# A change to a kernel

A Trainium2 kernel in raw Bass for eight cores. Each change is traced through the code before it is run; then its result is given, and at the end why.

## The inputs

From the reference program:

~~~python
kernel_name = 'mk_macaron_d1_jaxref_1024_02a5f0'
def setup_inputs(seed: int = 0):
    np.random.seed(seed)
    _w = jnp.asarray
    def _L0_attn_setup():
        import jax, jax.numpy as jnp
        import numpy as np
        D_MODEL = 1024
        N_HEADS = 16
        HEAD_DIM = D_MODEL // N_HEADS
        key = jax.random.key(seed)
        ks = jax.random.split(key, 9)
        B, T = (2, 2048)
        s = 1.0 / np.sqrt(D_MODEL)
        x = jax.random.normal(ks[0], (B, T, D_MODEL), dtype=jnp.float32)
        Wq = jax.random.uniform(ks[1], (D_MODEL, D_MODEL), jnp.float32, -s, s)
        bq = jax.random.uniform(ks[2], (D_MODEL,), jnp.float32, -s, s)
        Wk = jax.random.uniform(ks[3], (D_MODEL, D_MODEL), jnp.float32, -s, s)
        bk = jax.random.uniform(ks[4], (D_MODEL,), jnp.float32, -s, s)
        Wv = jax.random.uniform(ks[5], (D_MODEL, D_MODEL), jnp.float32, -s, s)
        bv = jax.random.uniform(ks[6], (D_MODEL,), jnp.float32, -s, s)
        Wp = jax.random.uniform(ks[7], (D_MODEL, D_MODEL), jnp.float32, -s, s)
        bp = jax.random.uniform(ks[8], (D_MODEL,), jnp.float32, -s, s)
        return {'x': x, 'Wq': Wq, 'bq': bq, 'Wk': Wk, 'bk': bk, 'Wv': Wv, 'bv': bv, 'Wp': Wp, 'bp': bp}
    _L0_attn_in = _L0_attn_setup()
    def _L0_ffn_setup():
        import jax, jax.numpy as jnp
        import numpy as np
        E = 8
        K = 2
        D = 1024
        B, N = (4, 4096)
        DC = 512
        key = jax.random.key(seed)
        ks = jax.random.split(key, 6)
        x = jax.random.normal(ks[0], (B, N, D), jnp.float32)
        cond = jax.random.normal(ks[1], (B, N, DC), jnp.float32)
        mask = jnp.ones((B, N), jnp.float32)
        W_shared = jax.random.normal(ks[2], (D, D), jnp.float32) * 0.02
        W_expert = jax.random.normal(ks[3], (D, D), jnp.float32) * 0.02
        W_gate = jax.random.normal(ks[4], (D, E - 1), jnp.float32) * 0.02
        bias = jnp.zeros((D,), jnp.float32)
        return dict(x=x, cond=cond, mask=mask, W_shared=W_shared, W_expert=W_expert, W_gate=W_gate, bias=bias)
    _L0_ffn_in = _L0_ffn_setup()
    _d = {
        "L0_attn_x": _L0_attn_in["x"],
        "L0_attn_Wq": _L0_attn_in["Wq"],
        "L0_attn_bq": _L0_attn_in["bq"],
        "L0_attn_Wk": _L0_attn_in["Wk"],
        "L0_attn_bk": _L0_attn_in["bk"],
        "L0_attn_Wv": _L0_attn_in["Wv"],
        "L0_attn_bv": _L0_attn_in["bv"],
        "L0_attn_Wp": _L0_attn_in["Wp"],
        "L0_attn_bp": _L0_attn_in["bp"],
        "L0_ffn_cond": _L0_ffn_in["cond"],
        "L0_ffn_mask": _L0_ffn_in["mask"],
        "L0_ffn_W_shared": _L0_ffn_in["W_shared"],
        "L0_ffn_W_expert": _L0_ffn_in["W_expert"],
        "L0_ffn_W_gate": _L0_ffn_in["W_gate"],
        "L0_ffn_bias": _L0_ffn_in["bias"],
    }
    _x0 = _d["L0_attn_x"]
    _d["L0_attn_x"] = jax.random.normal(jax.random.fold_in(jax.random.key(seed), 1), (16, 2048, 1024), dtype=_x0.dtype)
    del _x0
    return _d
~~~

## The kernel

This version passes the check below. Parts that the changes do not touch are left out, as marked.

~~~python
import contextlib
import numpy as np
import concourse.bass as bass
import concourse.mybir as mybir
from concourse.bass_utils import run_bass_kernel_spmd
F32 = mybir.dt.float32
BF16 = mybir.dt.bfloat16
AF = mybir.ActivationFunctionType
ALU = mybir.AluOpType
AX = mybir.AxisListType
D = 1024
SEQ = 2048
NSEQ = 2
NCHUNK = 8
NTILE = 32
DCN = 8
HPN = 8
EPS = 1e-5
SCALE = 0.125
BOUND = -0.55 * SCALE
# ... lines 21 to 26 left out
QUADS = [(i // 4, i % 4, hp, j, i * HPN + hp) for i in range(NCHUNK) for hp in range(HPN)
         for j in range(0, 4 * (i % 4) + 4, 2)]
NQUAD = len(QUADS)
NUNIT = NCHUNK * HPN
START = [0] * (NUNIT + 1)
DIAG = [0] * (NQUAD + 1)
# ... lines 33 to 39 stand in the diff
    _size = 512 + 1024 * (_u // HPN % 4 + 1)
    _best = None
    for _pos in [RING - _size, 0] + [e for _, e in LOC[-4:]]:
        if _pos + _size <= RING:
            _v = max([-1, _u - 4] + PRED[-1:] + [v for v in range(_u) if LOC[v][0] < _pos + _size and _pos < LOC[v][1]])
# ... lines 45 to 47 left out
    PRED.append(_best[0])
def is_end(k):
    return 0 <= k < NQUAD and k + 1 == START[QUADS[k][4] + 1]
def is_diag(k):
    return 0 <= k < NQUAD and DIAG[k + 1] > DIAG[k]
def k_off(c, j):
    return max(0, j - 4 * c) * 128
WSLOT = [j % 14 for j in range(32)] + [4, 5, 6, 7, 8, 9, 0, 1] + [7, 8, 9, 8, 9, 9, 14, 15]
WUSE = [sum(WSLOT[i] == WSLOT[j] for i in range(j)) for j in range(48)]
# ... lines 57 to 70 left out
def a_order():
    o = [("ld", n) for n in range(4)] + [("bl", 0)] + [("wl", j) for j in range(8)]
    o += [("ld", n) for n in range(4, 8)] + [("wl", j) for j in range(8, 14)]
    cast = list(range(16, 40))
# ... lines 75 to 199 left out
def c_order():
    o = []
    for i in range(NCHUNK):
        fs = ffn_order(1, i - 1) if i else []
        if i < 7:
# ... lines 205 to 208 left out
            if i == 1:
                first = [[("r", 2, 0)]] + [[("a", 2, n), ("xf", 2, n), ("t", 2, n)] for n in range(4)]
                first += [[], [("ga", 1, 0)], [("gb", 1, 0)]]
            else:
                first = [[], [("ga", 1, i - 1)], [("gb", 1, i - 1)]] if i else []
# ... lines 214 to 228 left out
        else:
            o += [("ga", 1, 6), ("gb", 1, 6)]
            half = fs.index(("f", 1, 25, 0))
# ... lines 232 to 245 left out
            o += [("t", 2, 31), ("ga", 1, 7)]
            o += [("gb", 1, 7)] + ffn_order(1, 7)
    return o
HEAVY = ("q", "k", "v", "f", "p")
DIRECT = NUNIT - 2
def loaded_by(i):
    return min(HPN * i + HPN, DIRECT) - 1
def step_cols(k):
# ... lines 254 to 355 stand in the diff
            u = stores.pop(0)[0]
            out.append(("os", u))
            stored.add(u)
# ... lines 359 to 369 stand in the diff
SHARED = {}
EARLY = [0] * 8
_uses = [0] * 8
# ... lines 373 to 391 stand in the diff
for _e in ORDER:
    if _e[0] == "a":
        XNUSE[_e] = len(XNUSE)
XNENTRY = {v: k for k, v in XNUSE.items()}
TDMA = {}
for _e in ORDER:
    if by_dma(_e):
        _m = XNUSE[("a",) + _e[1:]] % NXN
        TDMA[_e] = (_m, 1 + sum(v[0] == _m for v in TDMA.values()))
RCOUNT = {}
_n = [0, 0, 0]
for _e in ORDER:
    if _e[0] in ("r", "rt"):
        _n[_e[1]] += 1
        for _t in range(4) if _e[0] == "r" else [_e[2]]:
            RCOUNT[_e[1], 4 * _e[2] + _t if _e[0] == "r" else _t] = _n[_e[1]]
def x_home(n):
    return (n, 0) if n < 8 else ((n - 8) % NXA, (n - 8) // NXA + 1)
def qk_n(i, hp, is_k):
    return 16 * i + 8 * is_k + hp
def build_program():
# ... lines 413 to 428 left out
    qd = nc.dram_tensor("qd", [NSEQ, HPN, 128, SEQ], BF16, kind="Internal").ap()
# ... lines 430 to 432 left out
    with contextlib.ExitStack() as st:
        def sb(name, shape, dt):
            return st.enter_context(nc.sbuf_tensor(name, shape, dt))
        def sem(name):
            return st.enter_context(nc.semaphore(name))
        WF = sb("WF", [128, DCN, D], BF16)
        WP = sb("WP", [128, DCN, D], BF16)
        WQKV = sb("WQKV", [128, 3, DCN, D], BF16)
        WGT = sb("WGT", [128, DCN, 7], BF16)
        WGS = sb("WGS", [128, DCN, 7], F32)
        BQ = sb("BQ", [128, DCN], F32)
        BK = sb("BK", [128, DCN], F32)
# ... lines 445 to 450 left out
        SEL = sb("SEL", [128, 2, 128], BF16)
# ... lines 452 to 455 left out
        DSB = sb("DSB", [128, 2, 512], BF16)
# ... lines 457 to 461 left out
        XT2 = sb("XT2", [128, 2, DCN, 512], BF16)
# ... lines 463 to 468 left out
        RS = sb("RS", [128, 3, 2, 4], F32)
# ... lines 470 to 483 left out
        MB = sb("MB", [128, NCHUNK, 4, 2], F32)
        PS = st.enter_context(nc.psum_tensor("PS", [128, 8, 512], F32))
        S_BANK, O_BANK, D_BANK = 0, 4, 5
# ... lines 487 to 504 left out
        def xt(l, i):
            if l == 0 and i != 1:
                return XT1[:, :, :]
            return XT2[:, i % 2, :, :]
# ... lines 509 to 513 left out
        def otc(i):
            return XT1[:, :, :] if i % 2 == 0 else WQKV[:, 0, :, 0:512]
# ... lines 516 to 521 left out
        def ptile(k):
            if k % 3 < 2:
                return PT[:, k % 3, :, :]
            return ATT[:, RING:RING + 2048].rearrange("p (a f) -> p a f", a=4)
# ... lines 526 to 530 left out
        def sbank(e):
            return PS[:, SHARED[e][0], :]
# ... lines 533 to 539 left out
        d_x1 = [sem("d_x1%d" % i) for i in range(8)]
# ... lines 541 to 546 left out
        d_os = [sem("d_os%d" % i) for i in range(2)]
        d_ol = [sem("d_ol%d" % i) for i in range(2)]
        p_sh = [sem("p_sh%d" % i) for i in range(8)]
# ... lines 550 to 555 stand in the diff
        v_s = [sem("v_stats%d" % l) for l in range(3)]
        v_a = [sem("v_apply%d" % l) for l in range(3)]
        v_mk = sem("v_mask")
# ... lines 559 to 562 left out
        a_wc = sem("a_wcast")
        a_br = sem("a_brow")
        a_r = [sem("a_rstd%d" % l) for l in range(3)]
# ... lines 566 to 571 stand in the diff
        g_wc = sem("g_wcast")
        def filled(e, entry):
            b, m = SHARED[entry]
            e.wait_ge(p_sh[b], m + 1)
        def read_out(e, entry):
            b, m = SHARED[entry]
            e.wait_ge(r_sh[b], m + 1)
        def transposed(e, entry):
            if entry in TDMA:
                b, m = TDMA[entry]
                e.wait_ge(d_t[b], 16 * m)
            else:
                read_out(e, entry)
        def was_filled(instr, entry):
            instr.then_inc(p_sh[SHARED[entry][0]], 1)
        def was_read(instr, entry):
            instr.then_inc(r_sh[SHARED[entry][0]], 1)
# ... lines 589 to 600 left out
        def summed(e, j):
            e.wait_ge(v_ws, j + 1 - 2 * (j > 5) - (j - 3) * (3 < j < 6))
            if j > 3:
                e.wait_ge(g_ws, min(2, j - 3))
# ... lines 605 to 612 left out
        def cast(e, j):
            m = sum(p <= j for p in ON_POOL)
            if j - 15 - m:
                e.wait_ge(a_wc, j - 15 - m)
            if m:
                e.wait_ge(g_wc, m)
        def cast_piece(e, j, copy):
            w, dc = divmod(j - 16, 8)
# ... lines 621 to 625 left out
        def normalised_tile(e, entry):
# ... lines 627 to 629 left out
            if n and (entry in ON_ACT) != (("a", l, n - 1) in ON_ACT):
                e.wait_ge(v_a[l], n)
# ... lines 632 to 638 left out
        def store_qk(e, en):
            i, hp = en[1], en[2]
# ... lines 641 to 645 left out
        def store_v(e, en):
# ... lines 647 to 649 left out
            e.dma_start(out=vd[m // 16, :, :, m % 16, :].rearrange("h p f -> p h f"),
                        in_=VST[:, m % NVT, :].rearrange("p (h f) -> p h f", h=HPN)).then_inc(d_v[m % NVT], 16)
        def gpsimd_program(e):
# ... lines 653 to 680 left out
            for en in ORDER:
                if en[0] == "xf":
# ... lines 683 to 685 left out
                    e.wait_ge(v_a[l], m + 1)
# ... lines 687 to 709 left out
                elif en[0] == "bc":
# ... lines 711 to 721 left out
                    m.then_inc(g_ot, 1)
        G_CONST = 16
        def sync_program(e):
            for en in ORDER:
                if en[0] == "wl" and en[1] < 48:
# ... lines 727 to 730 left out
                    else:
                        dc = j % 8
# ... lines 733 to 735 left out
                    if j >= 46:
                        e.wait_ge(d_x1[j - 46], 16 * (x_home(j - 20)[1] + 1))
                        e.wait_ge(v_a[1], j - 19)
# ... lines 739 to 743 left out
                elif en[0] == "ld":
                    m = en[1]
                    b, use = x_home(m)
                    if use:
                        e.wait_ge(d_x1[b], 16 * use)
                        e.wait_ge(v_a[1], (m - 8 if use == 1 else m - NXA) + 1)
                    e.dma_start(out=xtile(0, m), in_=x_in[m * 128:(m + 1) * 128, :]).then_inc(d_xa[b], 16)
                elif en[0] == "sx":
# ... lines 752 to 754 left out
                    if l == 0:
                        e.dma_start(out=x1d[m], in_=xtile(0, m)).then_inc(d_x1[x_home(m)[0]], 16)
# ... lines 757 to 763 left out
                elif en[0] == "al":
                    u = en[1]
                    i, hp = divmod(u, HPN)
                    s, c = divmod(i, 4)
                    if hp == 0:
                        last = qk_n(i, HPN - 1, 1)
                        for b in range(NQK):
                            e.wait_ge(d_qk[b], 16 * ((last - b) // NQK + 1))
# ... lines 772 to 775 left out
                    if PRED[u] >= 0:
                        e.wait_ge(p_pv, START[PRED[u] + 1])
                    w = (c + 1) * 512
                    e.dma_start(out=qtile(u), in_=qd[s, hp, :, c * 512:w]).then_inc(d_al[u % 4], 16)
                    e.dma_start(out=ktile(u), in_=kd[s, hp, :, 0:w]).then_inc(d_al[u % 4], 16)
                    e.dma_start(out=vtile(u).rearrange("p (j f) -> p j f", f=128),
                                in_=vd[s, hp, :, 0:4 * c + 4, :]).then_inc(d_al[u % 4], 16)
                elif en[0] == "t" and en in TDMA:
                    l, n = en[1], en[2]
                    x = old_tile_free(e, en)
                    e.wait_ge(v_a[l], n + 1)
                    e.dma_start_transpose(out=x, in_=XN[:, XNUSE[("a", l, n)] % NXN, :]).then_inc(
                        d_t[TDMA[en][0]], 16)
                elif en[0] == "os" and en[1] < DIRECT:
                    u = en[1]
                    e.wait_ge(g_ot, u + 1)
                    e.dma_start(out=od[u // HPN, u % HPN], in_=OTT[:, u % 2, :]).then_inc(d_os[u % 2], 16)
                elif en[0] == "ol":
# ... lines 794 to 802 left out
                    e.dma_start(out=otc(i)[:, 0:hps, :],
                                in_=od[i, 0:hps].rearrange("h p f -> p h f")).then_inc(d_ol[i % 2], 16)
                elif en[0] == "xl":
                    m = en[1]
                    b, use = x_home(m)
                    e.wait_ge(d_x1[b], 16 * (use + 1))
                    if m < 2:
                        cast(e, 46 + m)
                    if m < NXA:
                        e.wait_ge(d_x1[m], 16 * 5)
                        e.wait_ge(v_a[1], NTILE)
                    elif m < NXC:
                        filled(e, ("v", NTILE - 1, 1))
# ... lines 816 to 818 left out
            for b in range(NXC):
                e.wait_ge(d_o[b], 16 * ((NTILE - 1 - b) // NXC + 1))
        def tensor_program(e):
            e.wait_ge(g_c, G_CONST)
            after = set()
            def bank_free(en):
                b, m = SHARED[en]
                if m:
                    e.wait_ge(r_sh[b], m)
                if en in ATTENDED and b < S_BANK + 4 and b not in after:
                    e.wait_ge(a_ex, 2 * NQUAD)
                elif en in ATTENDED and b in (O_BANK, D_BANK) and b not in after:
# ... lines 831 to 854 stand in the diff
                vv = vtile(u)
                e.wait_ge(a_ex, 2 * k + 2)
                if is_diag(k):
                    e.wait_ge(v_mk, DIAG[k + 1])
                if j == 0:
                    if u:
                        e.wait_ge(v_oe, u)
                    else:
                        e.wait_ge(r_sh[O_BANK], EARLY[O_BANK])
                for m in range(2):
                    off = k_off(c, j + m)
                    v = (j + m) * 128
                    for g in range(4):
                        e.matmul(PS[32 * g:32 * g + 32, O_BANK, off:512],
                                 vv[:, v + 32 * g:v + 32 * g + 32], ptile(k)[:, 2 * m + g // 2, off:512],
                                 start=(j + m == 0), stop=(j + m == end))
                for m in range(2):
                    off = k_off(c, j + m)
                    for h in range(2):
                        g = 2 * h + (m if c else 0)
                        i = e.matmul(PS[32 * g:32 * g + 32, D_BANK, off:512], ONES[:, 0:32],
                                     ptile(k)[:, 2 * m + h, off:512],
                                     start=(j == 0 and (m == 0 or c > 0)),
# ... lines 878 to 938 stand in the diff
                    r = XNUSE[("a", l, n)] % NXN
                    bank_free(en)
                    e.wait_ge(v_a[l], n + 1)
                    pv = sbank(en).bitcast(BF16)
                    for dc in range(DCN):
                        i = e.transpose(pv[:, dc * 128:(dc + 1) * 128],
                                        XN[:, r, dc * 128:(dc + 1) * 128], IDE[:, :])
                    was_filled(i, en)
                elif kind == "bb":
                    r, h = en[1], en[2]
                    bank_free(en)
                    e.wait_ge(a_br, r + 1)
                    was_filled(e.matmul(sbank(en), ONES[0:1, :], CASTS[r][:, h * 512:(h + 1) * 512],
                                        start=True, stop=True), en)
                elif kind == "ga":
                    l, i = en[1], en[2]
                    x = xt(2 * l, i)
                    bank_free(en)
                    if l == 0 and i == 0:
                        e.wait_ge(v_c, 2)
                    for t in range(4):
                        transposed(e, ("t", 2 * l, 4 * i + t))
                        for dc in range(DCN):
                            m = e.matmul(sbank(en)[:, t * 8:t * 8 + 7], x[:, dc, t * 128:(t + 1) * 128],
                                         WGT[:, dc, :], start=(dc == 0),
                                         stop=(dc == DCN - 1))
                    was_filled(m, en)
                elif kind == "n":
                    w, i = en[1], en[2]
                    bank_free(en)
                    e.wait_ge(g_sq, 16 * i + 8 * w + 8)
                    for hp in range(HPN):
                        a, b = hp % 4, hp // 4
                        m = e.matmul(sbank(en)[32 * a:32 * a + 32, :], BD[:, b, :], SQ[:, hp, :],
                                     start=(b == 0), stop=(b == 1))
                    was_filled(m, en)
                elif kind == "b2":
                    s = en[1]
                    bank_free(en)
                    e.wait_ge(v_dg, s + 1)
# ... lines 979 to 988 stand in the diff
                nonlocal nch
                instr.then_inc(v_ch, 1)
                nch += 1
                e.wait_ge(v_ch, nch)
            def half_stats(l, n, h):
                i, t = divmod(n, 4)
                b = n % 8
                m = e.bn_stats(BNS[:, b, 6 * h:6 * h + 6], xtile(l, n)[:, h * 512:(h + 1) * 512])
                if h:
                    step(m)
                    e.bn_aggr(MV[:, l, i % 2, t, :], BNS[:, b, :]).then_inc(v_s[l], 1)
            e.memset(PS[:, D_BANK, :], 0.0).then_inc(v_c, 1)
            for en in ORDER:
                kind = en[0]
                if kind == "st":
                    n = en[1]
                    e.wait_ge(d_xa[x_home(n)[0]], 16 * (x_home(n)[1] + 1))
                    half_stats(0, n, 0)
                    half_stats(0, n, 1)
                elif kind == "bc0":
                    e.wait_ge(d_g, 16)
                    e.tensor_copy(WGT[:, :, :], WGS[:, :, :]).then_inc(v_c, 1)
# ... lines 1011 to 1016 stand in the diff
                    filled(e, en)
                    x = old_tile_free(e, en)
                    was_read(e.tensor_copy(x, sbank(en).bitcast(BF16).rearrange("p (c f) -> p c f", c=DCN)), en)
                elif kind == "a" and en not in ON_ACT:
                    l, n = en[1], en[2]
                    i, t = divmod(n, 4)
                    xn = normalised_tile(e, en)
                    e.tensor_scalar(xn, xtile(l, n), MV[:, l, i % 2, t, 0:1],
                                    RS[:, l, i % 2, t:t + 1], ALU.subtract, ALU.mult).then_inc(v_a[l], 1)
                elif kind == "ga":
                    l, i = en[1], en[2]
                    filled(e, en)
                    g = sbank(en)[:, 0:32].rearrange("p (t g) -> p t g", g=8)[:, :, 0:7]
                    step(e.tensor_reduce(GM[:, :], g, axis=AX.X, op=ALU.max))
                    i = e.tensor_tensor(GD[:, :, 0:7], g, GM[:, :].unsqueeze(2).broadcast_to([128, 4, 7]),
                                        ALU.subtract)
                    was_read(i, en)
                elif kind == "gb":
# ... lines 1035 to 1037 left out
                    step(m)
                    step(e.tensor_tensor(GT[:, :], G8[:, :, 0:1].rearrange("p t o -> p (t o)"),
                                         G8[:, :, 1:2].rearrange("p t o -> p (t o)"), ALU.add))
                    step(e.reciprocal(GR[:, :], GT[:, :]))
                    step(e.scalar_tensor_tensor(GW[:, :, :], G8[:, :, 0:2], 0.5,
                                                GR[:, :].unsqueeze(2).broadcast_to([128, 4, 2]),
                                                ALU.mult, ALU.mult))
                    step(e.tensor_reduce(GG[:, en[2] % 2, :], GW[:, :, :], axis=AX.X, op=ALU.add))
                elif kind == "f":
                    l, n, h = en[1], en[2], en[3]
                    x = xtile(2 * l, n)[:, h * 512:(h + 1) * 512]
                    filled(e, en)
# ... lines 1050 to 1058 stand in the diff
                    if m == 0:
                        e.wait_ge(d_b, 16 * 4)
                    if m >= NQK:
                        e.wait_ge(d_qk[m % NQK], 16 * (m // NQK))
                        e.wait_ge(g_sq, m - NQK + 1)
                    filled(e, en)
                    bias = BQ if kind == "q" else BK
                    was_read(e.tensor_scalar(QKS[:, m % NQK, :], sbank(en), bias[:, hp:hp + 1], None, ALU.add), en)
                elif kind == "v":
# ... lines 1068 to 1070 left out
                    if n == 2 and h == 0:
                        read_out(e, ("bb", 2, 1))
                    if n == 0:
                        read_out(e, ("bb", 1, h))
                    filled(e, en)
                    was_read(e.tensor_tensor(VST[:, n % NVT, h * 512:(h + 1) * 512], sbank(en),
                                             BV[:, h * 512:(h + 1) * 512], ALU.add), en)
# ... lines 1078 to 1081 left out
                elif kind == "b1":
                    i = en[1]
                    read_out(e, ("n", 1, i))
                    step(e.tensor_reduce(NM[:, :], NQN[:, 1, i // 4 * 4:i + 1], axis=AX.X, op=ALU.max))
                    step(e.tensor_scalar(NV[:, :], NQN[:, 0, i:i + 1], NM[:, 0:1], BOUND, ALU.add, ALU.mult))
                    e.tensor_scalar(DG[:, :], IDE[:, :], NV[:, 0:1], None, ALU.mult).then_inc(v_dg, 1)
                elif kind == "b2":
                    filled(e, en)
                    i = e.tensor_reduce(MB[:, en[1], :, :],
                                        sbank(en)[:, 0:128].rearrange("p (a r) -> p a r", r=32)[:, :, 0:4].rearrange(
                                            "p a (b h) -> p a b h", h=2), axis=AX.X, op=ALU.min)
                    was_read(i, en)
                elif kind == "mk":
                    k = en[1]
                    c, j = QUADS[k][1], QUADS[k][3]
                    e.wait_ge(a_ex, 2 * k + 2)
                    p = diagonal(ptile(k), k_off(c, j))
                    tri = TRI[:, :].unsqueeze(1).unsqueeze(1).broadcast_to([128, 2, 2, 128])
                    e.tensor_tensor(p, p, tri, ALU.mult).then_inc(v_mk, 1)
                elif kind == "oe":
                    u = en[1]
# ... lines 1103 to 1109 stand in the diff
                    n, h = en[1], en[2]
                    x = xtile(2, n)[:, h * 512:(h + 1) * 512]
# ... lines 1112 to 1119 stand in the diff
                kind = en[0]
                if kind == "bl":
                    e.dma_start(out=ROWS[0], in_=b_f).then_inc(d_f, 16)
                    e.dma_start(out=WGS[:, :, :], in_=wg).then_inc(d_g, 16)
# ... lines 1124 to 1127 left out
                elif kind == "br":
# ... lines 1129 to 1132 left out
                    else:
                        e.wait_ge(d_f, 16)
                        e.activation(CASTS[0], ROWS[0], AF.Copy, scale=0.5).then_inc(a_br, 1)
                elif kind == "bb":
                    r, h = en[1], en[2]
                    filled(e, en)
# ... lines 1139 to 1143 left out
                elif en in ON_ACT:
# ... lines 1145 to 1147 left out
                    e.activation(xn, xtile(l, n), AF.Identity, bias=NMR[:, t:t + 1],
                                 scale=RS[:, l, i % 2, t:t + 1]).then_inc(v_a[l], 1)
# ... lines 1150 to 1155 left out
                elif kind == "r":
                    l, i = en[1], en[2]
                    e.wait_ge(v_s[l], 4 * i + 4)
                    e.activation(LV[:, l, :], MV[:, l, i % 2, :, 1:2].rearrange("p t o -> p (t o)"),
                                 AF.Ln, bias=EPSC).then_inc(a_ch, 1)
                    nch += 1
                    e.wait_ge(a_ch, nch)
                    e.activation(RS[:, l, i % 2, :], LV[:, l, :], AF.Exp, scale=-0.5).then_inc(a_r[l], 1)
                elif kind == "rt":
                    l, n = en[1], en[2]
                    i, t = divmod(n, 4)
                    e.wait_ge(v_s[l], n + 1)
                    e.activation(LV[:, l, t:t + 1], MV[:, l, i % 2, t, 1:2],
                                 AF.Ln, bias=EPSC).then_inc(a_ch, 1)
                    nch += 1
                    norm = ("a", l, n) in ON_ACT
                    if norm:
                        e.activation(NGM[:, t:t + 1], MV[:, l, i % 2, t, 0:1], AF.Copy, scale=-1.0).then_inc(a_ch, 1)
                        nch += 1
                    e.wait_ge(a_ch, nch)
                    e.activation(RS[:, l, i % 2, t:t + 1], LV[:, l, t:t + 1], AF.Exp, scale=-0.5).then_inc(a_r[l], 1)
                    if norm:
                        e.wait_ge(a_r[l], RCOUNT[l, n])
                        e.activation(NMR[:, t:t + 1], NGM[:, t:t + 1], AF.Copy,
                                     scale=RS[:, l, i % 2, t:t + 1]).then_inc(a_ch, 1)
                        nch += 1
                        e.wait_ge(a_ch, nch)
# ... lines 1183 to 1213 stand in the diff
            block.tensor(tensor_program)
            block.vector(vector_program)
            block.scalar(scalar_program)
            block.sync(sync_program)
# ... lines 1218 to 1252 left out
~~~

## The check

Each version is built for the chip and then run in the instruction-level simulator with its race detector on. The run must end, and the outputs must be finite and agree with the reference within bounds. A version can fail by a data race, a semaphore race, a deadlock, NaN or inf, wrong values, a read of memory that it has not written, or a refusal by the build. The simulator fills memory that was never written with NaN and refuses most reads of bytes that still belong to an earlier tile. The race detector takes semaphore waits and drains, with what follows from them, as order. Queue order serves between TensorE's matmuls and transposes, except in the row-tile case below; on another engine it does not order a compute instruction's write after an earlier compute instruction's read, whatever the distance. It also counts as data races, when nothing orders them, two engines on one PSUM bank and 32-partition quadrant, reads included; two matmuls from different row tiles of one tiling mode into one bank and quadrant; and two Pool instructions in which different Q7 cores both read or both write the same 16 partitions, the cores being counted from each operand's start partition. A wait on an engine's compute instruction covers its earlier compute instructions. Most reads of SBUF or PSUM bytes last written under another tensor's name are refused, padding included.

## Change 1, to the kernel above

~~~diff
--- before.py
+++ after.py
@@ -33,7 +33,7 @@
 for _k, _q in enumerate(QUADS):
     START[_q[4] + 1] = _k + 1
     DIAG[_k + 1] = DIAG[_k] + (_q[3] >= 4 * _q[1])
-LAG = 2
+NPT = 3
 RING = 10240
 LOC, PRED = [], []
 for _u in range(NUNIT):
@@ -254,102 +254,58 @@
     c, j = QUADS[k][1], QUADS[k][3]
     return [512 - k_off(c, j + m) for m in range(2)]
 def valued(k):
-    if k >= NQUAD:
-        return [k - LAG]
-    m = k - START[QUADS[k][4]]
-    if m < 2:
-        return [k - LAG] if k >= LAG else []
-    return [] if m % 2 else [k - LAG, k - LAG + 1]
+    return [k - 2, k - 1] if k >= 2 else []
 def scalar_work(k):
     w = sum(250 + 1.68 * n for n in step_cols(k)) if k < NQUAD else 0
-    return w + 1230 * is_end(k - LAG - 1)
+    return w + 1230 * is_end(k)
 def tensor_work(k):
-    n = 0.42 * sum(step_cols(k)) if k < NQUAD else 0
-    v = valued(k)
-    return 240 + n + 120 * bool(v) + 0.62 * sum(sum(step_cols(q)) for q in v)
+    return 190 + 1.05 * sum(step_cols(k)) if k < NQUAD else 0
 MATMUL = 213
 NDC = 8
+def follow(e):
+    if e[0] == "f" and e[1] == 0 and e[2] >= 8:
+        return [("hs", 1, e[2], e[3])]
+    if e[0] == "p":
+        return [("hs", 2, e[1], e[2])]
+    return []
+def feeds(light, e):
+    if light[0] == "ol":
+        return e[0] == "p" and e[1] // 4 == light[1]
+    if light[0] != "t":
+        return False
+    if e[0] == "f":
+        return light[1] == 2 * e[1] and light[2] == e[2]
+    return e[0] in ("q", "k", "v") and light[1] == 1 and light[2] // 4 == (e[1] // 4 if e[0] == "v" else e[1])
 def make_order():
     other = a_order() + c_order()
+    heavy = [e[0] in HEAVY for e in other]
+    first = other.index(("v", 3, 1))
+    last = len(other)
+    left = LEFT
+    while left:
+        last -= 1
+        left -= heavy[last]
+    total = sum(heavy[first + 1:last])
+    ready = [sum(heavy[first + 1:other.index(("v", 4 * i + 3, 1)) + 1]) + 6 for i in range(NCHUNK)]
     out = []
-    k = avail = before = loaded = 0
+    pos = k = avail = before = loaded = ended = p = hold = wait = pend = 0
+    credit = 0.0
     stored = set()
+    ends, stores = [], []
+    split = None
     def loads():
         nonlocal loaded
-        while loaded < NUNIT and START[loaded + 1] <= avail and START[PRED[loaded] + 1] <= max(0, k - LAG):
+        while loaded < NUNIT and START[loaded + 1] <= avail and PRED[loaded] < ended:
             out.append(("al", loaded))
             loaded += 1
-    heavy = [e[0] in HEAVY for e in other]
-    first = other.index(("v", 3, 1))
-    end = len(other) - 1
-    left = 26
-    while left:
-        left -= heavy[end]
-        end -= 1
-    total = sum(heavy[first + 1:end + 1])
-    ready = [sum(heavy[first + 1:other.index(("v", 4 * i + 3, 1)) + 1]) + 6 for i in range(NCHUNK)]
-    elapsed = need = 0
-    ends, stores = [], []
-    p = hold = wait = pend = 0
-    def step():
-        nonlocal k, elapsed, need
-        out.append(("qd", k))
-        v = k - LAG
-        if is_end(v):
-            out.append(("oe", QUADS[v][4]))
-            ends.append(QUADS[v][4])
-        if is_diag(k - 1):
-            out.append(("mk", k - 1))
-        elapsed = tensor_work(k) + min(max(0, elapsed - need), 500)
-        need = 2500
-        if k < NQUAD:
-            slow = 0
-            for i in range(QUADS[k][4] // HPN, NCHUNK):
-                until = ready[i + 1] if i + 1 < NCHUNK else total
-                todo = range(k, START[HPN * (i + 1)])
-                ahead = max(1, until - p) * NDC * MATMUL + sum(tensor_work(q) for q in todo)
-                slow = max(slow, ahead / sum(scalar_work(q) for q in todo))
-            need = scalar_work(k) * slow
-        k += 1
-        loads()
-    def spread():
-        u = ends.pop(0)
-        out.append(("bc", u))
-        stores.append([u, 2])
-    for n, e in enumerate(other):
-        if e[0] == "ol":
-            while loaded_by(e[1]) not in stored:
-                if ends:
-                    spread()
-                elif stores:
-                    u = stores.pop(0)[0]
-                    out.append(("os", u))
-                    stored.add(u)
-                else:
-                    step()
-        if e[0] == "pt" or not heavy[n]:
-            out.append(e)
-            continue
-        if n > first:
-            p += 1
-            hold -= 1
-            wait -= 1
-            if wait == 0:
-                avail = pend
-                loads()
-            for m in range(NDC):
-                free = NQUAD <= k < NQUAD + LAG or k < avail and (hold < 0 or k < before)
-                if ends:
-                    if not m and elapsed >= 2400 and (not free or elapsed + 4 * MATMUL >= need):
-                        spread()
-                        if free:
-                            step()
-                elif free and elapsed >= need and m not in (1, NDC - 1):
-                    if m:
-                        out.append(("pt", e, m))
-                    step()
-                elapsed += MATMUL
-        out.append(e)
+    def counted(e):
+        nonlocal p, hold, wait, avail, pend, before
+        p += 1
+        hold -= 1
+        wait -= 1
+        if wait == 0:
+            avail = pend
+            loads()
         for s in stores:
             s[1] -= 1
         while stores and stores[0][1] <= 0:
@@ -359,11 +315,122 @@
         if e[0] == "v" and e[1] % 4 == 3 and e[2] == 1:
             pend, wait = START[HPN * (e[1] // 4) + HPN], 2 if e[1] > 3 else 5
             hold, before = wait + 4, START[HPN * (e[1] // 4)]
-    while ends or stores:
-        if ends:
-            spread()
-        out.append(("os", stores.pop(0)[0]))
+    def single():
+        nonlocal pos
+        e = other[pos]
+        pos += 1
+        out.append(e)
+        out.extend(follow(e))
+        if pos > first:
+            counted(e)
+    def pair():
+        n = pos + 1
+        while n < last and not heavy[n]:
+            n += 1
+        if n >= last or any(feeds(t, other[n]) for t in other[pos + 1:n]):
+            return None
+        return other[pos], other[pos + 1:n], other[n]
+    def free():
+        return k == NQUAD or k < avail and (hold < 0 or k < before)
+    def spread():
+        while ends:
+            u = ends.pop(0)
+            out.append(("bc", u))
+            stores.append([u, 4])
+    def cycle(half):
+        nonlocal k, pos, split, ended
+        if is_diag(k - 2):
+            out.append(("mk", k - 2))
+        out.append(("sc", k - 1, 0))
+        now = split
+        if not now:
+            now = pair()
+            out.append(("half", now[0], now[2], 0, NDC))
+        out.append(("sc", k - 1, 1))
+        if k < NQUAD:
+            out.append(("sc", k, 0))
+        if is_diag(k - 1):
+            out.append(("mk", k - 1))
+        if split or not half:
+            out.append(("half", now[0], now[2], 1, NDC - 2))
+        if k < NQUAD:
+            out.append(("sc", k, 1))
+        if split or not half:
+            out.append(("half", now[0], now[2], 1, NDC))
+        spread()
+        out.append(("vl", k))
+        if split or not half:
+            x, between, y = now
+            pos += 2 + len(between)
+            if y[0] == "f" and any(t[0] == "gb" for t in between):
+                out.extend([x] + between + [y] + follow(x) + follow(y))
+            else:
+                out.extend([x, y] + follow(x) + follow(y) + between)
+        if is_end(k - 1):
+            out.append(("oe", ended))
+            ends.append(ended)
+            ended += 1
+        loads()
+        if split or not half:
+            counted(x)
+            counted(y)
+            split = None
+        else:
+            split = now
+        k += 2
+    def pace():
+        slow = 0
+        for i in range(QUADS[min(k, NQUAD - 1)][4] // HPN, NCHUNK):
+            until = ready[i + 1] if i + 1 < NCHUNK else total
+            todo = range(k - 1, START[HPN * (i + 1)])
+            ahead = max(1, until - p) * NDC * MATMUL + sum(tensor_work(q) for q in todo)
+            slow = max(slow, ahead / max(1, sum(scalar_work(q) for q in todo)))
+        return slow * (scalar_work(k - 1) + scalar_work(k)) - tensor_work(k - 1) - tensor_work(k)
+    while pos < len(other):
+        e = other[pos]
+        if not heavy[pos]:
+            if e[0] == "ol":
+                while loaded_by(e[1]) not in stored:
+                    if ends:
+                        spread()
+                    u = stores.pop(0)[0]
+                    out.append(("os", u))
+                    stored.add(u)
+            out.append(e)
+            pos += 1
+            continue
+        if pos <= first or pos >= last or k > NQUAD:
+            single()
+            if pos >= last and ends:
+                spread()
+            continue
+        if k == 0 and free():
+            out.extend([("sc", 0, 0), ("sc", 0, 1)])
+            k = 2
+            single()
+            continue
+        if not free():
+            single()
+            continue
+        if split:
+            cycle(True)
+            credit = 0.0
+            continue
+        due = pace() + credit
+        if not pair() or due > 2.5 * NDC * MATMUL:
+            credit -= NDC * MATMUL
+            single()
+        elif due < 1.5 * NDC * MATMUL and k < NQUAD:
+            cycle(True)
+            credit = 0.0
+        else:
+            cycle(False)
+            credit = max(-0.0, due - 2 * NDC * MATMUL)
+    assert k > NQUAD and not ends
+    for u, _ in stores:
+        out.append(("os", u))
     return out
+LEFT = 22
 ORDER = make_order()
 def by_dma(e):
     return e[0] == "t" and (e[1], e[2] // 4) not in ((0, 0), (0, 1), (1, 0), (2, NCHUNK - 1))
@@ -373,19 +440,31 @@
 _banks = (6, 7, 0, 1, 2, 3, 4)
 _turn = 0
 for _e in ORDER:
-    if _e[0] == "pt":
-        _e = _e[1]
-    if _e == ("qd", 0):
+    if _e == ("sc", 0, 0):
         EARLY = list(_uses)
         _banks = (6, 7)
     elif _e == ("oe", NUNIT - 1):
-        _banks = (6, 7, 0, 1, 2, 3, 4, 5)
-    if _e[0] in ("bb", "t", "ga", "f", "q", "k", "v", "n", "b2", "bc", "p") and not by_dma(_e) and _e not in SHARED:
-        _b = _banks[_turn % len(_banks)]
-        _turn += 1
-        SHARED[_e] = (_b, _uses[_b])
-        _uses[_b] += 1
+        _banks = (6, 7, 1, 2, 3, 4, 5)
+    for _h in _e[1:3] if _e[0] == "half" else [_e]:
+        if _h[0] == "pt":
+            _h = _h[1]
+        if _h[0] in ("bb", "t", "ga", "f", "q", "k", "v", "n", "b2", "p") and not by_dma(_h) and _h not in SHARED:
+            _b = _banks[_turn % len(_banks)]
+            _turn += 1
+            SHARED[_h] = (_b, _uses[_b])
+            _uses[_b] += 1
 ATTENDED = {_e for _e in ORDER[ORDER.index(("oe", NUNIT - 1)):] if _e in SHARED}
+HALVES = {_e[1]: _k + 1 for _k, _e in enumerate([_e for _e in ORDER if _e[0] == "half" and _e[3] == 0])}
+SPREAD_AT = {}
+SPREAD_BY = [0] * (NQUAD + 1)
+_n = _k = 0
+for _e in ORDER:
+    if _e[0] == "bc":
+        SPREAD_AT[_e[1]] = _k
+        _n += 1
+    elif _e[0] == "sc" and _e[2] == 0:
+        _k = _e[1]
+        SPREAD_BY[_k] = _n
 ON_DVE = {("t", 0, 4), ("t", 0, 5)} | {("t", 1, _n) for _n in range(4)}
 ON_ACT = {("a", 0, _n) for _n in range(4, 8)} | {("a", 1, _n) for _n in range(3)}
 XNUSE = {}
@@ -550,6 +629,8 @@
         r_sh = [sem("r_sh%d" % i) for i in range(8)]
         p_qk = sem("p_scores")
         p_pv = sem("p_values")
+        p_bc = sem("p_spread")
+        p_half = sem("p_half")
         v_ch = sem("v_chain")
         v_ws = sem("v_wsum")
         g_ws = sem("g_wsum")
@@ -566,6 +647,7 @@
         a_ge = sem("a_gate")
         a_ex = sem("a_exp")
         a_rc = sem("a_recip")
+        a_ln = sem("a_logsum")
         g_b = [sem("g_bias0"), sem("g_biasp"), sem("g_bias2")]
         g_sq = sem("g_square")
         g_ot = sem("g_ot")
@@ -831,24 +913,25 @@
                     e.wait_ge(v_oe, NUNIT)
                 if en in ATTENDED:
                     after.add(b)
-            def scores(k):
+            def scores(k, m):
                 s, c, hp, j, u = QUADS[k]
                 q, kk = qtile(u), ktile(u)
-                if k == START[u]:
+                if k == START[u] and m == 0:
                     e.wait_ge(d_al[u % 4], 48 * (u // 4 + 1))
-                for m in range(2):
-                    off = k_off(c, j + m)
-                    if k:
-                        e.wait_ge(a_ex, 2 * (k - 1) + m + 1)
-                    else:
-                        for h in range(2):
-                            e.wait_ge(r_sh[S_BANK + 2 * m + h], EARLY[S_BANK + 2 * m + h])
+                off = k_off(c, j + m)
+                if k:
+                    e.wait_ge(a_ex, 2 * (k - 1) + m + 1)
+                    if m == 0 and SPREAD_BY[k] > SPREAD_BY[k - 1]:
+                        e.wait_ge(a_ln, SPREAD_BY[k])
+                else:
                     for h in range(2):
-                        i = e.matmul(PS[:, S_BANK + 2 * m + h, off:512],
-                                     kk[64 * h:64 * h + 64, (j + m) * 128:(j + m + 1) * 128],
-                                     q[64 * h:64 * h + 64, off:512],
-                                     start=True, stop=True)
-                    i.then_inc(p_qk, 1)
+                        e.wait_ge(r_sh[S_BANK + 2 * m + h], EARLY[S_BANK + 2 * m + h])
+                for h in range(2):
+                    i = e.matmul(PS[:, S_BANK + 2 * m + h, off:512],
+                                 kk[64 * h:64 * h + 64, (j + m) * 128:(j + m + 1) * 128],
+                                 q[64 * h:64 * h + 64, off:512],
+                                 start=True, stop=True)
+                i.then_inc(p_qk, 1)
             def values(k):
                 s, c, hp, j, u = QUADS[k]
                 end = 4 * c + 3
@@ -878,61 +961,81 @@
                                      stop=(j + m >= end - (1 if c else 0)))
                 i.then_inc(p_pv, 1)
             done = {}
+            def begin(en):
+                bank_free(en)
+                if en[0] in ("q", "k"):
+                    if en[2] == 0:
+                        for t in range(4):
+                            transposed(e, ("t", 1, 4 * en[1] + t))
+                        if en[1] == 0:
+                            cast(e, 31 if en[0] == "k" else 23)
+                elif en[0] == "v" and en[1:] == (0, 0):
+                    cast(e, 39)
+                elif en[0] == "p":
+                    i, t = divmod(en[1], 4)
+                    if t == 0 and en[2] == 0:
+                        e.wait_ge(d_ol[i % 2], 16 * (i // 2 + 1))
+                    if en[1:] == (0, 0):
+                        cast(e, 47)
+            def operands(en, dc):
+                if en[0] in ("q", "k"):
+                    i, hp = en[1], en[2]
+                    return WQKV[:, int(en[0] == "k"), dc, hp * 128:(hp + 1) * 128], XT2[:, i % 2, dc, :]
+                n, h = en[-2], en[-1]
+                i, t = divmod(n, 4)
+                if en[0] == "f":
+                    return xt(2 * en[1], i)[:, dc, t * 128:(t + 1) * 128], WF[:, dc, h * 512:(h + 1) * 512]
+                if en[0] == "v":
+                    return XT2[:, i % 2, dc, t * 128:(t + 1) * 128], WQKV[:, 2, dc, h * 512:(h + 1) * 512]
+                return otc(i)[:, dc, t * 128:(t + 1) * 128], WP[:, dc, h * 512:(h + 1) * 512]
             def product(en, upto):
-                kind = en[0]
-                begin = done.get(en, 0)
+                start = done.get(en, 0)
                 done[en] = upto
-                if not begin:
-                    bank_free(en)
-                if kind in ("q", "k"):
-                    i, hp = en[1], en[2]
-                    w = int(kind == "k")
-                    if not begin and hp == 0:
-                        for t in range(4):
-                            transposed(e, ("t", 1, 4 * i + t))
-                        if i == 0:
-                            cast(e, 31 if w else 23)
-                else:
-                    n, h = en[-2], en[-1]
-                    i, t = divmod(n, 4)
-                if kind == "v" and n == 0 and h == 0 and not begin:
-                    cast(e, 39)
-                if kind == "p" and not begin:
-                    if t == 0 and h == 0:
-                        e.wait_ge(d_ol[i % 2], 16 * (i // 2 + 1))
-                    if n == 0 and h == 0:
-                        cast(e, 47)
-                for dc in range(begin, upto):
-                    if kind == "f":
-                        if en[1] == 0 and n == 0 and dc % 2 == 0:
-                            summed(e, 4 * h + dc // 2)
-                        a = xt(2 * en[1], i)[:, dc, t * 128:(t + 1) * 128]
-                        b = WF[:, dc, h * 512:(h + 1) * 512]
-                    elif kind == "v":
-                        a = XT2[:, i % 2, dc, t * 128:(t + 1) * 128]
-                        b = WQKV[:, 2, dc, h * 512:(h + 1) * 512]
-                    elif kind == "p":
-                        if n == NTILE - 4 and h == 0 and dc >= DIRECT % HPN:
-                            e.wait_ge(g_ot, NUNIT + dc - HPN + 1)
-                        a = otc(i)[:, dc, t * 128:(t + 1) * 128]
-                        b = WP[:, dc, h * 512:(h + 1) * 512]
-                    else:
-                        a = WQKV[:, w, dc, hp * 128:(hp + 1) * 128]
-                        b = XT2[:, i % 2, dc, :]
+                if not start:
+                    begin(en)
+                for dc in range(start, upto):
+                    if en[0:3] == ("f", 0, 0) and dc % 2 == 0:
+                        summed(e, 4 * en[3] + dc // 2)
+                    if en == ("p", NTILE - 4, 0) and dc >= DIRECT % HPN:
+                        e.wait_ge(g_ot, NUNIT + dc - HPN + 1)
+                    a, b = operands(en, dc)
                     m = e.matmul(sbank(en), a, b, start=(dc == 0), stop=(dc == DCN - 1))
                 if upto == DCN:
                     was_filled(m, en)
+            def halves(x, y, phase, upto):
+                start = done.get((x, phase), 0)
+                done[x, phase] = upto
+                done[x] = done[y] = DCN
+                if not phase and not start:
+                    begin(x)
+                    begin(y)
+                if phase and not start:
+                    e.wait_ge(p_half, HALVES[x])
+                upper, lower = (x, y) if not phase else (y, x)
+                for dc in range(start, upto):
+                    a, b = operands(upper, dc)
+                    m = e.matmul(sbank(upper), a[0:64], b[0:64], start=(phase == 0 and dc == 0),
+                                 stop=(phase == 1 and dc == DCN - 1))
+                    a, b = operands(lower, dc)
+                    n = e.matmul(sbank(lower), a[64:128], b[64:128], start=(phase == 0 and dc == 0),
+                                 stop=(phase == 1 and dc == DCN - 1))
+                if not phase:
+                    n.then_inc(p_half, 1)
+                elif upto == DCN:
+                    was_filled(m, y)
+                    was_filled(n, x)
             for en in ORDER:
                 kind = en[0]
-                if kind == "qd":
-                    k = en[1]
-                    if k < NQUAD:
-                        scores(k)
-                    for v in valued(k):
+                if kind == "sc":
+                    scores(en[1], en[2])
+                elif kind == "vl":
+                    for v in valued(en[1]):
                         values(v)
+                elif kind == "half":
+                    halves(*en[1:])
                 elif kind == "pt":
                     product(en[1], en[2])
-                elif kind in HEAVY:
+                elif kind in HEAVY and done.get(en) != DCN:
                     product(en, DCN)
                 elif kind == "t" and en not in TDMA:
                     l, n = en[1], en[2]
@@ -979,10 +1082,15 @@
                     was_filled(e.matmul(sbank(en)[:, 0:128], ONES[:, :], DG[:, :], start=True, stop=True), en)
                 elif kind == "bc":
                     u = en[1]
-                    bank_free(en)
+                    e.wait_ge(a_ex, 2 * SPREAD_AT[u] + 1)
+                    if u:
+                        e.wait_ge(a_ln, u)
                     e.wait_ge(v_ds, u + 1)
-                    was_filled(e.matmul(sbank(en), SEL[:, 0 if u // HPN % 4 else 1, :], DSB[:, u % 2, :],
-                                        start=True, stop=True), en)
+                    for g in range(4):
+                        i = e.matmul(PS[32 * g:32 * g + 32, S_BANK, :],
+                                     SEL[:, 0 if u // HPN % 4 else 1, 32 * g:32 * g + 32], DSB[:, u % 2, :],
+                                     start=True, stop=True)
+                    i.then_inc(p_bc, 1)
         def vector_program(e):
             nch = 0
             def step(instr):
@@ -1011,6 +1119,10 @@
                 elif kind == "s1":
                     read_out(e, ("f", 0) + en[1:])
                     half_stats(1, en[1], en[2])
+                elif kind == "hs":
+                    l, n, h = en[1:]
+                    read_out(e, ("f", 0, n, h) if l == 1 else ("p", n, h))
+                    half_stats(l, n, h)
                 elif kind == "ws" and en[1] not in (4, 5):
                     sum_pieces(e, en[1]).then_inc(v_ws, 1)
                 elif kind == "t" and en in ON_DVE:
@@ -1050,9 +1162,6 @@
                     e.wait_ge(g_b[2 * l], n + 1)
                     i = e.scalar_tensor_tensor(x, sbank(en), GG[:, n // 4 % 2, n % 4:n % 4 + 1], x, ALU.mult, ALU.add)
                     was_read(i, en)
-                    if l == 0 and n >= 8:
-                        read_out(e, en)
-                        half_stats(1, n, h)
                 elif kind in ("q", "k"):
                     i, hp = en[1], en[2]
                     m = qk_n(i, hp, kind == "k")
@@ -1103,7 +1212,7 @@
                     e.wait_ge(p_pv, START[u + 1])
                     if u >= 2:
                         e.wait_ge(g_ot, u - 1)
-                        filled(e, ("bc", u - 2))
+                        e.wait_ge(p_bc, u - 1)
                     e.tensor_copy(DSB[:, u % 2, :], PS[:, D_BANK, :]).then_inc(v_ds, 1)
                     e.tensor_copy(OS[:, u % 2, :], PS[:, O_BANK, :]).then_inc(v_oe, 1)
                 elif kind == "p":
@@ -1112,8 +1221,6 @@
                     filled(e, en)
                     e.wait_ge(g_b[1], n + 1)
                     was_read(e.tensor_tensor(x, x, sbank(en), ALU.add), en)
-                    read_out(e, en)
-                    half_stats(2, n, h)
         def scalar_program(e):
             nch = 0
             for en in ORDER:
@@ -1183,31 +1290,30 @@
                 elif kind == "ga":
                     read_out(e, en)
                     e.activation(GE[:, :, 0:7], GD[:, :, 0:7], AF.Exp).then_inc(a_ge, 1)
-                elif kind == "qd" and en[1] < NQUAD:
-                    k = en[1]
+                elif kind == "sc":
+                    k, m = en[1:]
                     s, c, hp, j, u = QUADS[k]
-                    if k == START[u // HPN * HPN]:
+                    if k == START[u // HPN * HPN] and m == 0:
                         read_out(e, ("b2", u // HPN))
-                    for m in range(2):
-                        off = k_off(c, j + m)
-                        e.wait_ge(p_qk, 2 * k + m + 1)
-                        if k == 0:
-                            e.wait_ge(v_a[1], 8)
-                            e.wait_ge(d_x1[6], 16)
-                            e.wait_ge(d_x1[7], 16)
-                        if k > LAG:
-                            e.wait_ge(p_pv, k - LAG)
-                        e.activation(ptile(k)[:, 2 * m:2 * m + 2, off:512],
-                                     PS[:, S_BANK + 2 * m:S_BANK + 2 * m + 2, off:512], AF.Exp,
-                                     bias=MB[:, u // HPN, hp % 4, hp // 4:hp // 4 + 1], scale=SCALE).then_inc(a_ex, 1)
+                    off = k_off(c, j + m)
+                    e.wait_ge(p_qk, 2 * k + m + 1)
+                    if k == 0 and m == 0:
+                        e.wait_ge(v_a[1], 8)
+                        e.wait_ge(d_x1[6], 16)
+                        e.wait_ge(d_x1[7], 16)
+                    if k >= NPT:
+                        e.wait_ge(p_pv, k - NPT + 1)
+                    e.activation(ptile(k)[:, 2 * m:2 * m + 2, off:512],
+                                 PS[:, S_BANK + 2 * m:S_BANK + 2 * m + 2, off:512], AF.Exp,
+                                 bias=MB[:, u // HPN, hp % 4, hp // 4:hp // 4 + 1], scale=SCALE).then_inc(a_ex, 1)
                 elif kind == "bc":
                     u = en[1]
-                    filled(e, en)
+                    e.wait_ge(p_bc, u + 1)
                     if u >= 2:
                         e.wait_ge(g_ot, u - 1)
                     rr = RR[:, u % 2, :]
-                    was_read(e.activation(rr, sbank(en), AF.Ln), en)
-                    read_out(e, en)
+                    e.activation(rr, PS[:, S_BANK, :], AF.Ln).then_inc(a_ln, 1)
+                    e.wait_ge(a_ln, u + 1)
                     e.activation(rr, rr, AF.Exp, scale=-1.0).then_inc(a_rc, 1)
         EPSC = EPS
         with nc.Block() as block:
~~~

### Trace

1. Hunks in order.
 - `LAG` becomes `NPT = 3`.
 - `valued`, the cost functions and `make_order` are rewritten. They now emit `sc`, `half`, `vl` and `hs`.
 - Bank assignment: `bc` leaves SHARED, and the final rotation drops bank 0.
 - New tables are `HALVES`, `SPREAD_AT` and `SPREAD_BY`. New semaphores are `p_bc`, `p_half` and `a_ln`.
 - `scores(k, m)` handles one step.
 - `product` is split into `begin`, `operands` and `product`, and `halves` is added.
 - `bc` writes S_BANK (bank 0) in four 32-column pieces.
 - VectorE gets `hs` in place of the inline statistics, and `oe` waits on `p_bc`.
 - ScalarE gets `sc` with `p_pv >= k - NPT + 1`, and Ln reads bank 0.

2. Quad coverage. Each (i, hp) has 2, 4, 6 or 8 quads, so NQUAD = 2 * 8 * 20 = 320 and every START is even.
 - Start: `sc 0` twice, then k = 2. The cycle at k = 2 emits sc(1), sc(2) and `vl 2`, which runs values 0 and 1.
 - Middle, k = 100: sc(99), sc(100), values 98 and 99.
 - Last, k = 320: sc(319), no sc(320), values 318 and 319. Then k = 322 and only single products follow.
 - `mk` is emitted for k-2 and k-1, in rising order, before `vl`. DIAG counts match, and all 320 quads appear once.

3. Does the three-slot `ptile` ring overwrite a tile that is still being read? The exp of k waits `p_pv >= k - 2`, so values 0..k-3 are done, and k-3 is the earlier holder of slot k % 3. For sc(100) that is values 97, issued in `vl 98`, one cycle earlier on TensorE. There is neither a race nor a circular wait. Values k wait `a_ex >= 2k + 2`, which covers both exps.

4. Score banks 0 to 3. `scores(k, m)` waits `a_ex >= 2(k-1) + m + 1`, the exp that read the same bank pair. Row tile h always writes bank 2m + h, so no score bank receives two row tiles from the scores.

5. Does `bc` in bank 0 collide with the scores? It waits `a_ex >= 2*SPREAD_AT[u] + 1`, and SPREAD_AT is the last quad whose m = 0 step stands before it. That exp has therefore read bank 0.
 - The next `scores(k, 0)` waits `a_ln >= SPREAD_BY[k]` whenever the count grew, so Ln has left the bank.
 - Two `bc` in a row are kept apart by `if u: e.wait_ge(a_ln, u)`.
 - `SEL` and `DSB` span 128 partitions, so the four pieces are column tiles, each in its own quadrant.
 - After the last `oe`, bank 0 is in no rotation. Closed by the `a_ex` and `a_ln` waits together.

6. ScalarE inside `bc`. The removed `read_out(e, en)` ordered Exp after Ln on `rr`. `e.wait_ge(a_ln, u + 1)` now does this. The overwrite of RR is still held by `g_ot >= u - 1`. DSB reuse in `oe` waits `p_bc >= u - 1`, the completion of `bc(u-2)`.

7. `halves`: do two row tiles meet in one bank? Phase 0 puts rows 0-63 of x in x's bank and rows 64-127 of y in y's. Phase 1 swaps them. The Trainium skill's PSUM page says that different row tiles may not access one bank at the same time, so issue order is not enough.
 - `e.wait_ge(p_half, HALVES[x])` stands at the start of phase 1. The increment is on the last phase 0 matmul, and a wait on it covers the earlier ones.
 - HALVES numbers phase 0 entries 1, 2, 3, and each increments once.
 - x and y take consecutive turns of (6, 7), so their banks differ.
 - `start` is set once per bank, in phase 0, so phase 1 accumulates. K = 64 slices of bf16 at partitions 0 and 64 are legal operands.
 - Reuse of either bank by a later pair passes `bank_free`. Closed.

8. `was_filled(m, y)` and `was_filled(n, x)` come on the final matmul of each bank. VectorE evacuates x and then y through `filled`. The bank use numbers were assigned at the `half` entry, ahead of the entries in `between`, and TensorE runs them in that order too.

9. Entries in `between` move behind y on TensorE. Does y lose a wait that one of them carried? `begin` has no transpose wait for "f". In the straight order only `ga` carries `transposed(e, ("t", 2 * l, 4 * i + t))`. `feeds` rejects a pair over a `t` of y's own tile, but not over `ga`. If `ga` and its `gb` stood between x and y = f(1, 24, 0), TensorE would read XT2 without a `d_t` wait. The special branch for `gb` reorders VectorE only.

10. Does that pairing occur? For i from 2 to 6 the printed lists put `ga` and `gb` in separate slots. If a product stands between those slots, `ga` is issued ahead of the pair. For i = 7, `o += [("ga", 1, 6), ("gb", 1, 6)]` are adjacent. The next product stands in left-out lines, and the parity of pairing cannot be formed by hand. This stays open.

11. A split pair crossing `if not free(): single()`, which stands before `if split`: if k reached `avail`, or `before` under a hold, after the first half, phase 1 would never be emitted and `filled` would hang. A split starts only when `due < 1.5 * NDC * MATMUL`, and `pace` takes the maximum over later chunks. About 330 products over 160 cycles gives near two per cycle, so splits should be uncommon. k = NQUAD counts as free. It is not shown to happen.

12. Statistics. `hs` follows its product, waits `read_out`, and `half_stats` keeps the h = 0, h = 1 order before `bn_aggr`. Tiles 0-7 keep `s1`, so no statistic runs twice or is lost.

13. Loads. `PRED[loaded] < ended` is a stricter emission test, and the wait `p_pv >= START[PRED[u] + 1]` stays. Two largest units take 2 * 4608 = 9216 of RING = 10240. If PRED[u] is u-2 or earlier, its values are issued at the latest in the cycle of START[u] - 2, ahead of the first scores of u. The choice of PRED is partly left out.

14. Weighing. The printed waits close the bank 0, `ptile`, DSB, RR and row-tile questions. The riskiest new access is the row-tile swap in banks 6 and 7, closed by `e.wait_ge(p_half, HALVES[x])`. A race from a `ga` overtaken by its f product comes first among the remaining doubts, then a hang from a split pair cut by `single()`. Neither follows from the printed lines, so the forecast is a pass with real doubt.

Verdict before the run: it passes the check (chance of passing: 60 in 100).

### Result

The version passed the check. It also gave the right result on a Trainium2 chip.

## Why change 1 passed

A near version failed with a data race:

~~~text
PsumBankConflict: PSUM bank conflict (core 0): PE WRITE(PS) and the earlier PE WRITE(PS) both use PSUM bank 7, partitions 0-31, and nothing orders them: the earlier instruction is PE instruction #631 and engine PE is only synchronized with PE instructions through #613. PSUM collision: two Tensor Engine matmuls from different row tiles (stationary operands at SBUF partitions 64 and 0, tiling mode 64x128) write the same PSUM bank quadrant (partitions 0-127 and 0-127) without ordering. The PE array runs different row tiles of one tiling mode concurrently; on trn2 this is NRT error 1004 (PSUM_COLLISION) at 4 or more fp32 columns per matmul and silently wrong sums at 1-2 columns.
[cut]
~~~

From that version to this one:

~~~diff
--- before.py
+++ after.py
@@ -342,9 +342,10 @@
         if is_diag(k - 2):
             out.append(("mk", k - 2))
-        out.extend([("sc", k - 1, 0), ("sc", k - 1, 1)])
+        out.append(("sc", k - 1, 0))
         now = split
         if not now:
             now = pair()
             out.append(("half", now[0], now[2], 0, NDC))
+        out.append(("sc", k - 1, 1))
         if k < NQUAD:
             out.append(("sc", k, 0))
@@ -352,5 +353,5 @@
             out.append(("mk", k - 1))
         if split or not half:
-            out.append(("half", now[0], now[2], 1, NDC // 2))
+            out.append(("half", now[0], now[2], 1, NDC - 2))
         if k < NQUAD:
             out.append(("sc", k, 1))
@@ -454,4 +455,5 @@
             _uses[_b] += 1
 ATTENDED = {_e for _e in ORDER[ORDER.index(("oe", NUNIT - 1)):] if _e in SHARED}
+HALVES = {_e[1]: _k + 1 for _k, _e in enumerate([_e for _e in ORDER if _e[0] == "half" and _e[3] == 0])}
 SPREAD_AT = {}
 SPREAD_BY = [0] * (NQUAD + 1)
@@ -629,4 +631,5 @@
         p_pv = sem("p_values")
         p_bc = sem("p_spread")
+        p_half = sem("p_half")
         v_ch = sem("v_chain")
         v_ws = sem("v_wsum")
@@ -1007,4 +1010,6 @@
                     begin(x)
                     begin(y)
+                if phase and not start:
+                    e.wait_ge(p_half, HALVES[x])
                 upper, lower = (x, y) if not phase else (y, x)
                 for dc in range(start, upto):
@@ -1015,5 +1020,7 @@
                     n = e.matmul(sbank(lower), a[64:128], b[64:128], start=(phase == 0 and dc == 0),
                                  stop=(phase == 1 and dc == DCN - 1))
-                if phase and upto == DCN:
+                if not phase:
+                    n.then_inc(p_half, 1)
+                elif upto == DCN:
                     was_filled(m, y)
                     was_filled(n, x)
~~~

The most fragile place is the row-tile swap in `halves`. Phase 0 sends rows 0–63 of x to x's bank and rows 64–127 of y to y's; phase 1 swaps the row halves while adding into the same two banks. The skill's PSUM page says different row tiles may not access one bank at the same time and that software must order them. TensorE queue order does not serve here.

`e.wait_ge(p_half, HALVES[x])` before phase 1 gives that order. `n.then_inc(p_half, 1)` sits on the last phase 0 matmul. By the check's rule, a wait on it covers the earlier ones, so both banks are settled.

The near version lacked that wait, increment, count and semaphore. Its message names two matmuls with stationary operands at partitions 64 and 0 in bank 7, tiling mode 64x128, with PE synchronized only through #613 while the earlier write is #631. The pair is likely y's phase 0 lower half and y's phase 1 upper half, since phase 1 begins with `upper, lower = (y, x)`; the message gives no source line. The moved `sc` entry puts the `a_ex` wait of `scores(k - 1, 1)` between the phases, but an exp whose scores were issued before phase 0 satisfies it, so it does not order the two phases; `NDC - 2` only alters the interleaving. The passing version also gave the right result on a chip.

The trace in hindsight. The forecast was right. Step 7 decided it: it named the row-tile swap, stated that issue order is not enough, and closed it with the `p_half` wait, exactly what the near version lacked. Two details were wrong without touching the verdict. Step 11 says that phase 1 of a cut split pair "would never be emitted"; `split` stays set, so a later `cycle(True)` would emit it, behind VectorE's entry for x and with `pos` advanced too far. Step 13 calls `PRED[loaded] < ended` stricter; the old test `START[PRED[loaded] + 1] <= max(0, k - LAG)` also opened only once the `oe` of that unit had been emitted, so the two agree. Recounted: 320 quads, `p_pv >= k - 2`, 9216 of 10240.

Two doors stayed open. The `ga` overtaken by its own product (steps 9 and 10) and the split pair cut by `single()` (step 11) depend on left-out order lines. The pass shows that neither an unordered read nor a hang arises in the order actually built. The "About 330 products" of step 11 and the `PRED` choice in step 13 also rested partly on left-out lines.

To carry over. When a matmul is split into K = 64 row halves that accumulate into one PSUM bank, check for a semaphore wait, counted per pair, or an explicit drain between the two row tiles' writes to that bank. TensorE issue order does not order different row tiles of one tiling mode that write one bank and quadrant.
